# A change to a kernel

A Trainium2 kernel in raw Bass. Each change is traced through the code before it is run; then its result is given, and at the end why.

## The inputs

From the reference program:

~~~python
kernel_name = 'mk_metaformer_d1_conv_nhwc256_r4_212c16'
~~~

The reference program's inputs, by name, type and shape:

~~~text
x: float32 [8, 16, 16, 64]
L0_conv_w_in: float32 [64, 64]
L0_conv_b_in: float32 [64]
L0_conv_dw_kernel: float32 [3, 3, 1, 64]
L0_conv_dw_bias: float32 [64]
L0_conv_ln_gamma: float32 [64]
L0_conv_ln_beta: float32 [64]
L0_conv_w_off: float32 [64, 144]
L0_conv_b_off: float32 [144]
L0_conv_w_mask: float32 [64, 72]
L0_conv_b_mask: float32 [72]
L0_conv_w_out: float32 [64, 64]
L0_conv_b_out: float32 [64]
L0_ffn_Wr: float32 [64, 8]
L0_ffn_br: float32 [8]
L0_ffn_ln_g: float32 [8, 64]
L0_ffn_ln_b: float32 [8, 64]
L0_ffn_W1: float32 [8, 64, 256]
L0_ffn_b1: float32 [8, 256]
L0_ffn_W2: float32 [8, 256, 64]
L0_ffn_b2: float32 [8, 64]
~~~

## The kernel

This version passes the check below. Parts that the changes do not touch are left out, as marked.

~~~python
from contextlib import ExitStack
import concourse.bass as bass
from concourse import mybir
F32 = mybir.dt.float32
F16 = mybir.dt.float16
ALU = mybir.AluOpType
ACT = mybir.ActivationFunctionType
AX = mybir.AxisListType
P = 128
B, H, W, C = 8, 16, 16, 64
G, K2 = 8, 9
GC = C // G
Q = G // 2
S = G * K2
TILES = B * H * W // P
PAIRS = B // 2
TP = TILES // PAIRS
HW = H * W
CELLS, LOC = 4, 5
KC = H * CELLS
NV = GC * 2 * LOC
NP = Q * K2
TR = 4
NG = NP // TR
PB = 6
NBK = NP // PB
WC = 3
SC = S // WC
E, HID = 8, 256
HC = HID // P
HR = 4
DR = 3
W_SCALE = 2.0 ** 8
V_SCALE = 2.0 ** 6
Z_SCALE = 2.0 ** 8
W1_SCALE = 2.0 ** 6
X_SCALE = 2.0 ** 6
LINKS = 41
BR = 33
NR = 97
PE_AT = {"samples_t": 1, "project_out": 3, "router_t": 9, "router": 11, "experts_t": 12, "outputs_t": 28,
         "input_t": 4, "convolve": 6, "project_in": 7, "conv_t": 14, "offsets": 16,
         "expert_in": [18, 19, 20, 21, 22, 23, 24, 25] + [26, 27, 28, 29, 30, 31, 32, 33],
         "expert_out": [21, 21, 22, 23, 24, 25, 26, 27] + [30, 30, 31, 31, 32, 33, 34, 35],
         "bias_1": [2, 4, 6, 8]}
ACT_AT = {"samples_out": 2, "z_out": 10, "router_exp": 16, "zn_out": 13, "outputs_out": 27,
          "pad_image": 5, "block_diagonal": 8, "conv_gelu": 15, "tap_exp": 20, "hat_x_abs": 21, "hat_x": 21,
          "hidden": [20, 20, 21, 22, 23, 24, 25, 26] + [27, 28, 29, 30, 31, 32, 33, 34],
          "row_abs": [23, 25, 27, 30], "row_hat": [24, 26, 28, 31], "row_high": [24, 26, 29, 32],
          "w1_high": [9, 11, 13],
          "row_abs_0": [-1, -1, 4, 12], "row_hat_0": [-1, -1, 5, 13], "row_high_0": [-1, -1, 6, 14]}
DVE_AT = {"input_moments": 0, "input_norm": 2, "input_low": 4, "conv_moments": 5, "image_low": 7, "conv_norm": 8, "coordinates": 12,
          "cells": 13, "row_distance": [14, 15, 16, 17], "tap_weights": 18,
          "residual": 3, "inner_norm": 5, "zn_norm": 7, "zn_low": 9, "route": 9, "expert_weights": 11, "combine": 19,
          "row_distance_0": [-1, -1, -1, 3], "bias_1": [2, 3, 4, 6], "w1_scale": 6, "w1_low": 9}
POOL_AT = {"rstd0": 1, "rstd1": 5, "rstd2": 2, "rstd3": 3, "hat_low": [8, 9, 10, 11],
           "hat_low_0": [-1, 1, 3, 6]}
TAP_SUM_AT = [2, 3, 4, 5]
def first(i):
    return isinstance(i, int) and i == 0
def last(i):
    return isinstance(i, int) and i == PAIRS - 1
CI = {}
_at = 0
for _name, _n in (("ident", P), ("ubase", S), ("vbase", 2 * S), ("pix", H), ("loc", LOC), ("thr", CELLS - 1),
                  ("before", E * E), ("mhalf", 4)):
    CI[_name] = (_at, _at + _n)
    _at += _n
NCONST = _at
def build(nc, x, affine, taps, biases, vectors, W1, b1, W2, b2, table, out):
    x_d = x.rearrange("b h w c -> (b h w) c").rearrange("(t p) c -> p t c", p=P)
    out_d = out.rearrange("b h w c -> (b h w) c").rearrange("(t p) c -> p t c", p=P)
    with ExitStack() as ctx:
        def sb(name, shape, dtype=F32):
            return ctx.enter_context(nc.sbuf_tensor(name, shape, dtype))
        def bank(name):
            return ctx.enter_context(nc.psum_tensor(name, [P, 512], F32))
        def sem(name):
            return ctx.enter_context(nc.semaphore(name))
        const = sb("const", [P, NCONST])
        x_tok = sb("x_tok", [P, TILES, C])
        aff = sb("aff", [C + 1, 2 * C + 3 * S + E])
        w_in_s = aff[0:C, 0:C]
        w_out_s = aff[:, C:2 * C]
        w_om = aff[:, 2 * C:2 * C + 3 * S]
        w_r = aff[:, 2 * C + 3 * S:]
        dw_high = sb("dw_high", [P, K2, C], F16)
        dw_low = sb("dw_low", [C, K2, C], F16)
        w_in_high = sb("w_in_high", [P, C], F16)
        w_in_low = sb("w_in_low", [C, C], F16)
        bias_raw = sb("bias_raw", [1, 2, C])
        bias = sb("bias", [BR, 2, C], F16)
        ones = sb("ones", [BR, P], F16)
        inside = sb("inside", [BR, H, CELLS], F16)
        vec = sb("vec", [C, 2 + E + E * (C + 1)])
        gam = vec[:, 0:1]
        bet = vec[:, 1:2]
        lng_t = vec[:, 2:2 + E]
        lnb_col = vec[:, 2 + E:].rearrange("c (e m) -> c e m", e=E)
        w1_high = sb("w1_high", [P, E * HID], F16)
        w1_low = sb("w1_low", [NR, E * HID], F16)
        w2_s = sb("w2_s", [P, E * HC, C])
        b2_bc = sb("b2_bc", [P, E * C])
        ident = const[:, CI["ident"][0]:CI["ident"][1]]
        before = const[:, CI["before"][0]:CI["before"][1]]
        mhalf = const[:, CI["mhalf"][0]:CI["mhalf"][1]]
        pix = const[:, CI["pix"][0]:CI["pix"][1]].unsqueeze(1)
        loc = const[:, CI["loc"][0]:CI["loc"][1]].unsqueeze(1)
        thr = const[:, CI["thr"][0]:CI["thr"][1]].unsqueeze(1)
        ubase = const[:, CI["ubase"][0]:CI["ubase"][1]].rearrange("p (q k g) -> p q k g", q=Q, g=2)
        vbase = [const[:, CI["vbase"][0] + h * S:CI["vbase"][0] + (h + 1) * S]
                 .rearrange("p (q k g) -> p q k g", q=Q, g=2) for h in range(2)]
        ln_sum = [sb(f"ln_sum{n}", [P, TP]) for n in range(4)]
        ln_mean = [sb(f"ln_mean{n}", [P, TP]) for n in range(4)]
        ln_ss = [sb(f"ln_ss{n}", [P, TP]) for n in range(4)]
        ln_var = [sb(f"ln_var{n}", [P, TP]) for n in range(4)]
        ln_rstd = [sb(f"ln_rstd{n}", [P, TP]) for n in range(4)]
        ln_xc = [sb(f"ln_xc{n}", [P, TP, C]) for n in range(4)]
        ln_sq = sb("ln_sq", [P, TP, C])
        x_in = sb("x_in", [P, TP, C])
        xn = sb("xn", [P, TP, C])
        xpad = sb("xpad", [P, 3, 2, H + 2, W], F16)
        x1n = sb("x1n", [P, TP, C])
        x1_t = sb("x1_t", [C + 1, TP * P])
        v_hi = sb("v_hi", [P, B, Q, GC, 2, LOC], F16)
        v_lo = sb("v_lo", [P, B, Q, GC, 2, LOC], F16)
        u = sb("u", [P, TP, S])
        v = sb("v", [P, TP, S])
        mx = sb("mx", [P, TP, G])
        es = sb("es", [P, TP, S])
        ex = es
        esum = sb("esum", [P, TP * Q, 2])
        rsum = sb("rsum", [P, TP * Q, 2])
        mask = es[:].rearrange("p t s -> p (t s)")
        past = sb("past", [P, TP * S, CELLS + 1])
        cell = sb("cell", [P, TP * S])
        uloc = cell
        dl = sb("dl", [P, TP * S, LOC])
        dv = [sb(f"dv{r}", [P, S, H]) for r in range(DR)]
        onehot = sb("onehot", [P, 2, TP * S, CELLS])
        hat_y = sb("hat_y", [P, 2, TP * S, H])
        hat_part = hat_y[:].rearrange("p o s y -> p o (s y)").bitcast(F16).rearrange("p o (n h) -> p o n h", h=2)
        wx = sb("wx", [P, 2, TP * NP, 2 * LOC])
        wk = [sb(f"wk{r}", [P, SC, H, CELLS]) for r in range(2)]
        wk_t = [sb(f"wk_t{r}", [P, TR, P]) for r in range(3)]
        prod = [sb(f"prod{r}", [P, NP, GC, 2 * LOC]) for r in range(2)]
        dw_bc, dw_h, dw_l = (prod[0][:, :, :, :].rearrange("p n c l -> p (n c l)")[:, i * K2 * C:(i + 1) * K2 * C]
                             .rearrange("p (k c) -> p k c", c=C) for i in range(3))
        samp = sb("samp", [P, TP, G, GC])
        samp_t = sb("samp_t", [C + 1, TP * P])
        x2 = sb("x2", [P, TP, C])
        out_s = x_tok
        z = sb("z", [P, TP, C])
        zn = sb("zn", [P, TP, C])
        z_t = samp_t
        zn_both = sb("zn_both", [P, TP * P], F16)
        zn_high = sb("zn_high", [NR, TP * P], F16)
        lg = sb("lg", [P, TP, E])
        lmax = sb("lmax", [P, TP])
        le = sb("le", [P, TP, E])
        lx = sb("lx", [P, TP, E])
        cmp_gt = sb("cmp_gt", [P, TP, E, E])
        cmp_eq = sb("cmp_eq", [P, TP, E, E])
        rank = sb("rank", [P, TP, E])
        rank_eq = sb("rank_eq", [P, TP, E])
        top = sb("top", [P, TP, E])
        ptop = sb("ptop", [P, TP, E])
        psm = sb("psm", [P, TP])
        prs = sb("prs", [P, TP])
        wexp = sb("wexp", [P, TP, E])
        h_all = sb("h_all", [P, HR, HC, 2 * P])
        h_t = [h_all[:, r, :, :] for r in range(HR)]
        w1_raw = h_all[0:C, :, :, :].rearrange("p r a n -> p (r a n)")
        bias_1 = h_all[C:C + 1, :, :, :].rearrange("p r a n -> p (r a n)")
        y_sb = sb("y_sb", [P, E // 2, 2 * P])
        yb = sb("yb", [P, 2 * E, C])
        ysum = sb("ysum", [P, 2, C])
        tr_ps = [bank(f"tr_ps{r}") for r in range(2)]
        ga_ps = [bank(f"ga_ps{r}") for r in range(2)]
        m_ps = [bank(f"m_ps{r}") for r in range(4)]
        s_x = sem("s_x")
# ... lines 182 to 199 left out
        s_xhi = sem("s_xhi")
        s_xpad = sem("s_xpad")
        s_conv = sem("s_conv")
        s_vps = sem("s_vps")
        s_vblk = sem("s_vblk")
# ... lines 205 to 250 left out
        N_X, N_TAB, N_WA, N_WD = 16, 16, 16 * 4, 16 * 4
        block = ctx.enter_context(nc.Block())
        @block.sync
        def _(sp):
# ... lines 255 to 260 left out
            sp.dma_start(w1_raw, W1).then_inc(s_wd, 16)
            sp.dma_start(bias_1, b1).then_inc(s_wd, 16)
            sp.dma_start(w2_s[:].rearrange("p a c -> p (a c)"), W2).then_inc(s_wd, 16)
            sp.dma_start(b2_bc[:], b2.to_broadcast([P, E * C])).then_inc(s_wd, 16)
# ... lines 265 to 269 left out
        def _(pool):
# ... lines 271 to 288 left out
            def rstd(n, count):
                pool.wait_ge(s_var[n], count)
                pool.tensor_tensor(ln_rstd[n][:], ln_var[n][:], mhalf, ALU.pow).then_inc(s_rstd[n], 1)
            def hat_low(a, t):
                pool.wait_ge(s_haty, TP * a + t + 1)
                words = hat_part[:, bass.ds(a % 2, 1), t * (S * H):(t + 1) * (S * H), :]
                pool.tensor_tensor(words[:, :, :, 0].rearrange("p o n -> p (o n)"), dv[t % DR][:].rearrange("p s y -> p (s y)"),
                                   words[:, :, :, 1].rearrange("p o n -> p (o n)"), ALU.subtract).then_inc(s_hlo, 1)
            def body(j, has_a, has_d):
                for c in range(TP * WC):
# ... lines 299 to 304 left out
                    pool.tensor_tensor(wk[c % 2][:],
# ... lines 306 to 309 left out
                                       ALU.mult).then_inc(s_wk, 1)
                    if c == POOL_AT["rstd0"] and has_a:
                        rstd(0, j + 2)
                    if c == POOL_AT["rstd2"] and has_d:
                        rstd(2, j)
                    if c == POOL_AT["rstd1"] and has_a:
                        rstd(1, j + 2)
                    if c == POOL_AT["rstd3"] and has_d:
                        rstd(3, j)
                    for t in range(TP):
                        if first(j) and c == POOL_AT["hat_low_0"][t]:
                            hat_low(0, t)
                        if has_a and c == POOL_AT["hat_low"][t]:
                            hat_low(j + 1, t)
            rstd(1, 1)
            hat_low(0, 0)
            body(0, True, False)
            with pool.Fori(1, PAIRS - 1) as j:
# ... lines 328 to 332 left out
        def _(dve):
            chain = [0, 0]
            def link(ins):
                chain[1] += 1
                ins.then_inc(s_chain, 1)
                dve.wait_ge(s_chain, chain[0] + chain[1])
            def moments(n, src, eps, read=None):
                link(dve.tensor_reduce(ln_sum[n][:], src, axis=AX.X, op=ALU.add))
                link(dve.tensor_scalar(ln_mean[n][:], ln_sum[n][:], 1.0 / C, None, ALU.mult))
                ins = dve.tensor_tensor(ln_xc[n][:], src, ln_mean[n][:].unsqueeze(2).to_broadcast([P, TP, C]), ALU.subtract)
                if read is None:
                    link(ins)
                else:
                    ins.then_inc(read[0], 1)
                    dve.wait_ge(read[0], read[1])
                link(dve.tensor_tensor(ln_sq[:], ln_xc[n][:], ln_xc[n][:], ALU.mult))
                link(dve.tensor_reduce(ln_ss[n][:], ln_sq[:], axis=AX.X, op=ALU.add))
                dve.tensor_scalar(ln_var[n][:], ln_ss[n][:], 1.0 / C, eps, ALU.mult, ALU.add).then_inc(s_var[n], 1)
            def normalise(n, dst, count, done):
                dve.wait_ge(s_rstd[n], count)
                dve.tensor_tensor(dst, ln_xc[n][:], ln_rstd[n][:].unsqueeze(2).to_broadcast([P, TP, C]),
                                  ALU.mult).then_inc(done, 1)
            def input_moments(a):
                link(dve.tensor_copy(x_in[:], x_tok[:, bass.ds(a * TP, TP), :]))
                moments(0, x_in[:], 1e-6)
            def input_low(a):
                dve.wait_ge(s_xhi, a + 1)
                src = m_ps[0][0:C, :].rearrange("c (i y x) -> c i y x", i=2, y=H)
                for dx in range(3):
                    lo, hi = max(0, 1 - dx), min(W, W + 1 - dx)
                    ins = dve.tensor_tensor(xpad[C:P, dx, :, 1:H + 1, lo:hi], src[:, :, :, lo + dx - 1:hi + dx - 1],
                                            xpad[0:C, dx, :, 1:H + 1, lo:hi], ALU.subtract)
                ins.then_inc(s_xpad, 1)
            def conv_moments(a):
                dve.wait_ge(s_conv, a + 1)
                moments(1, m_ps[2][:, 0:TP * C].rearrange("p (t c) -> p t c", c=C), 1e-6 * X_SCALE ** 2, (s_conv_rd, a + 1))
            def om_tile(t):
                return m_ps[2 + t // 2][:, 256 * (t % 2):256 * (t % 2) + 3 * S]
            def image_low(a):
                dve.wait_ge(s_vblk, a + 1)
                for i in range(2):
                    for g in range(2):
                        src = m_ps[3 - 3 * i][g * KC:(g + 1) * KC, 0:LOC * C].rearrange("p (l q g c) -> p g q c l", l=LOC, q=Q, g=2)
                        lo, hi = (v[g * KC:(g + 1) * KC, bass.ds(2 * a + i, 1), :, :, g, :]
                                  .rearrange("p o q c l -> p (o q) c l") for v in (v_lo, v_hi))
                        ins = dve.tensor_tensor(lo, src[:, g, :, :, :], hi, ALU.subtract)
                ins.then_inc(s_vlo, 1)
# ... lines 380 to 409 left out
            def row_distance(a, t):
                if t >= DR or not first(a):
                    dve.wait_ge(s_hlo, TP * a + (t - DR if t >= DR else 0) + (1 if t >= DR else 0))
                dve.tensor_tensor(dv[t % DR][:], v[:, t, :].unsqueeze(2).to_broadcast([P, S, H]),
                                  pix.to_broadcast([P, S, H]), ALU.subtract).then_inc(s_dv, 1)
            def tap_weights(a):
                dve.wait_ge(s_ex, a + 1)
                exv = ex[:].rearrange("p t (q k g) -> p (t q) k g", q=Q, g=2)
                link(dve.tensor_reduce(esum[:], exv.rearrange("p q k g -> p q g k"), axis=AX.X, op=ALU.add))
                link(dve.reciprocal(rsum[:], esum[:]))
                link(dve.tensor_tensor(mask.rearrange("p (q k g) -> p q k g", k=K2, g=2), exv,
                                       rsum[:].unsqueeze(2).to_broadcast([P, TP * Q, K2, 2]), ALU.mult))
                dve.wait_ge(s_hx, a + 1)
                dve.tensor_tensor(wx[:, bass.ds(a % 2, 1), :, :].rearrange("p o n (g l) -> p (o n g) l", l=LOC),
                                  dl[:], mask.unsqueeze(2).to_broadcast([P, TP * S, LOC]),
                                  ALU.mult).then_inc(s_wx, 1)
            def weigh(j, t, n):
                dve.wait_ge(s_ga, j * (TP * NG) + t * NG + -(-(n + 1) * PB // TR))
                dve.tensor_tensor(
                    prod[t % 2][:, n * PB:(n + 1) * PB, :, :],
                    ga_ps[n % 2][:, 0:PB * NV].rearrange("p (n c l) -> p n c l", n=PB, c=GC),
                    wx[:, bass.ds(j % 2, 1), t * NP + n * PB:t * NP + (n + 1) * PB, :].rearrange("p o n l -> p (o n) l")
                    .unsqueeze(2).to_broadcast([P, PB, GC, 2 * LOC]), ALU.mult).then_inc(s_ga_rd, 1)
            def tap_sum(j, t, q):
                dve.wait_ge(s_ga_rd, j * (TP * NBK) + t * NBK + TAP_SUM_AT[q] + 1)
                if t == 0 and q == 0 and not first(j):
                    dve.wait_ge(s_sT, j)
                ins = dve.tensor_reduce(
                    samp[:, t, 2 * q:2 * q + 2, :],
                    prod[t % 2][:, q * K2:(q + 1) * K2, :, :].rearrange("p k c (g l) -> p g c k l", g=2),
                    axis=AX.XY, op=ALU.add)
                if t == TP - 1 and q == Q - 1:
                    ins.then_inc(s_samp, 1)
            def add_bias_1(q):
                n = slice(q * 512, (q + 1) * 512)
                dve.wait_ge(s_lnb_ps, q + 1)
                dve.tensor_tensor(bias_1[:, n], m_ps[1][C:C + 1, :], bias_1[:, n], ALU.add).then_inc(s_bias, 1)
            def scale_w1():
                dve.wait_ge(s_lnb_ps, HR)
                for e in range(E):
                    ins = dve.tensor_scalar(w1_raw[:, e * HID:(e + 1) * HID], w1_raw[:, e * HID:(e + 1) * HID],
                                            lng_t[:, e:e + 1], W1_SCALE, ALU.mult, ALU.mult)
                ins.then_inc(s_w1s, 1)
            def low_w1():
                dve.wait_ge(s_w1h, 3)
                dve.wait_ge(s_bias, HR)
                dve.tensor_tensor(w1_low[0:C, :], w1_raw, w1_high[0:C, :], ALU.subtract)
                dve.scalar_tensor_tensor(w1_low[NR - 1:NR, :], bias_1, W1_SCALE, w1_low[C:C + 1, :],
                                         ALU.mult, ALU.subtract).then_inc(s_w1, 1)
            def residual(d, weighed=None):
                dve.wait_ge(s_proj, d + 1)
                if last(d):
                    dve.wait_ge(s_out, 2 * d)
                else:
                    dve.wait_ge(s_ga_rd, weighed)
                dve.tensor_tensor(x2[:], m_ps[1][:, 0:TP * C].rearrange("p (t c) -> p t c", c=C),
                                  x_tok[:, bass.ds(d * TP, TP), :], ALU.add).then_inc(s_x2, 1)
                dve.wait_ge(s_x2, d + 1)
                moments(2, x2[:], 1e-5)
            def inner_norm(d):
                normalise(2, z[:], d + 1, s_z)
                dve.wait_ge(s_z, d + 1)
                moments(3, z[:], 1e-5)
            def zn_low(d):
                dve.wait_ge(s_znt, d + 1)
                dve.scalar_tensor_tensor(zn_both[C:P, :], m_ps[0][0:C, :], Z_SCALE, zn_both[0:C, :],
                                         ALU.mult, ALU.subtract).then_inc(s_znl, 1)
# ... lines 477 to 495 left out
            def expert_weights(d):
                dve.wait_ge(s_lx, d + 1)
                link(dve.tensor_tensor(ptop[:], lx[:], top[:], ALU.mult))
                link(dve.tensor_reduce(psm[:], ptop[:], axis=AX.X, op=ALU.add))
                link(dve.reciprocal(prs[:], psm[:]))
                link(dve.tensor_tensor(wexp[:], ptop[:], prs[:].unsqueeze(2).to_broadcast([P, TP, E]), ALU.mult))
            def combine(d, i):
                dve.wait_ge(s_yt, 2 * d + i + 1)
                for t in range(2):
                    ins = dve.tensor_tensor(yb[:, t * E:(t + 1) * E, :],
                                            m_ps[2 + t][:, :].rearrange("p (e c) -> p e c", c=C),
                                            b2_bc[:].rearrange("p (e c) -> p e c", c=C), ALU.add)
                ins.then_inc(s_y_rd, 1)
                dve.wait_ge(s_y_rd, 2 * d + i + 1)
                wv = wexp[:, 2 * i:2 * i + 2, :].rearrange("p t e -> p (t e)").unsqueeze(2)
                link(dve.tensor_tensor(yb[:], yb[:],
                                       wv.to_broadcast([P, 2 * E, C]), ALU.mult))
                link(dve.tensor_reduce(ysum[:], yb[:].rearrange("p (t e) c -> p t c e", e=E), axis=AX.X, op=ALU.add))
                dve.tensor_tensor(out_s[:, bass.ds(d * TP + 2 * i, 2), :], ysum[:], x2[:, 2 * i:2 * i + 2, :], ALU.add).then_inc(s_out, 1)
            def body(j, has_a, has_d):
                dve.wait_ge(s_wx, j + 1)
                for m in range(TP * NBK):
                    if has_a:
                        if m == DVE_AT["input_moments"]:
                            input_moments(j + 1)
                        if m == DVE_AT["input_norm"]:
                            normalise(0, xn[:], j + 2, s_xn)
                        if m == DVE_AT["input_low"]:
                            input_low(j + 1)
                        if m == DVE_AT["conv_moments"]:
                            conv_moments(j + 1)
                        if m == DVE_AT["image_low"]:
                            image_low(j + 1)
                        if m == DVE_AT["conv_norm"]:
                            normalise(1, x1n[:], j + 2, s_x1n)
                        if m == DVE_AT["coordinates"]:
                            coordinates(j + 1)
                        if m == DVE_AT["cells"]:
                            cells(j + 1)
                        for t in range(TP):
                            if m == DVE_AT["row_distance"][t]:
                                row_distance(j + 1, t)
                            if first(j) and m == DVE_AT["row_distance_0"][t]:
                                row_distance(0, t)
                        if m == DVE_AT["tap_weights"]:
                            tap_weights(j + 1)
                    if has_d:
                        if m == DVE_AT["residual"]:
                            residual(j - 1, j * (TP * NBK) + m)
                        if m == DVE_AT["inner_norm"]:
                            inner_norm(j - 1)
                        if m == DVE_AT["zn_norm"]:
                            normalise(3, zn[:], j, s_zn)
                        if m == DVE_AT["zn_low"]:
                            zn_low(j - 1)
                        if m == DVE_AT["route"]:
                            route(j - 1)
                        if m == DVE_AT["expert_weights"]:
                            expert_weights(j - 1)
                        if m == DVE_AT["combine"]:
                            combine(j - 1, 0)
                    if first(j):
                        for q in range(HR):
                            if m == DVE_AT["bias_1"][q]:
                                add_bias_1(q)
                        if m == DVE_AT["w1_scale"]:
                            scale_w1()
                        if m == DVE_AT["w1_low"]:
                            low_w1()
                    weigh(j, m // NBK, m % NBK)
                    for q in range(Q):
                        if m % NBK == TAP_SUM_AT[q]:
                            tap_sum(j, m // NBK, q)
                if has_d:
                    combine(j - 1, 1)
            dve.wait_ge(s_x, N_X)
            input_moments(0)
            dve.wait_ge(s_tab, N_TAB)
            dve.wait_ge(s_wa, N_WA)
            dve.tensor_scalar(dw_h, dw_bc, X_SCALE, None, ALU.mult)
            dve.tensor_scalar(w_in_s, w_in_s, V_SCALE, None, ALU.mult)
            dve.tensor_scalar(bias_raw[:, 0, :], bias_raw[:, 0, :], X_SCALE, None, ALU.mult)
            link(dve.tensor_scalar(bias_raw[:, 1, :], bias_raw[:, 1, :], V_SCALE, None, ALU.mult))
            for half in range(2):
                rows = slice(half * C, (half + 1) * C)
                dve.tensor_tensor(dw_high[rows, :, :], ident[rows, rows].unsqueeze(1).to_broadcast([C, K2, C]),
                                  dw_h[rows, :, :], ALU.mult)
                dve.tensor_copy(w_in_high[rows, :], w_in_s)
            dve.wait_ge(s_zero, 1)
            link(dve.tensor_copy(bias[0:1, :, :], bias_raw[:]))
            dve.tensor_tensor(dw_l[0:C, :, :], ident[0:C, 0:C].unsqueeze(1).to_broadcast([C, K2, C]),
                              dw_h[0:C, :, :], ALU.mult)
            dve.tensor_tensor(w_in_low[:], w_in_s, w_in_high[0:C, :], ALU.subtract)
            link(dve.tensor_tensor(bias[BR - 1:BR, :, :], bias_raw[:], bias[0:1, :, :], ALU.subtract))
            dve.tensor_tensor(dw_low[:], dw_l[0:C, :, :], dw_high[0:C, :, :], ALU.subtract).then_inc(s_dwd, 1)
            normalise(0, xn[:], 1, s_xn)
            input_low(0)
            conv_moments(0)
            dve.wait_ge(s_zero, 2)
            image_low(0)
            normalise(1, x1n[:], 1, s_x1n)
            coordinates(0)
            row_distance(0, 0)
            cells(0)
            row_distance(0, 1)
            tap_weights(0)
            row_distance(0, 2)
            body(0, True, False)
            before_loop, chain[1] = chain[1], 0
            with dve.Fori(1, PAIRS - 1) as j:
                chain[0] = (j - 1) * LINKS + before_loop
                body(j, True, True)
            assert chain[1] == LINKS, chain[1]
            chain[0], chain[1] = before_loop + (PAIRS - 2) * LINKS, 0
            body(PAIRS - 1, False, True)
            residual(PAIRS - 1)
            inner_norm(PAIRS - 1)
            normalise(3, zn[:], PAIRS, s_zn)
            zn_low(PAIRS - 1)
            route(PAIRS - 1)
            expert_weights(PAIRS - 1)
            combine(PAIRS - 1, 0)
            combine(PAIRS - 1, 1)
        @block.scalar
        def _(act):
            act.wait_ge(s_zero, 1)
            act.wait_ge(s_wa, N_WA)
            def pad_image(a):
                act.wait_ge(s_xnT, a + 1)
                if not first(a):
                    act.wait_ge(s_vps, a)
                src = m_ps[0][0:C, :].rearrange("c (i y x) -> c i y x", i=2, y=H)
                for dx in range(3):
                    lo, hi = max(0, 1 - dx), min(W, W + 1 - dx)
                    ins = act.copy(xpad[0:C, dx, :, 1:H + 1, lo:hi], src[:, :, :, lo + dx - 1:hi + dx - 1])
                ins.then_inc(s_xhi, 1)
            def block_diagonal(a):
                act.wait_ge(s_vps, a + 1)
                for i in range(2):
                    for g in range(2):
                        src = m_ps[3 - 3 * i][g * KC:(g + 1) * KC, 0:LOC * C].rearrange("p (l q g c) -> p g q c l", l=LOC, q=Q, g=2)
                        ins = act.copy(v_hi[g * KC:(g + 1) * KC, bass.ds(2 * a + i, 1), :, :, g, :]
                                       .rearrange("p o q c l -> p (o q) c l"), src[:, g, :, :, :])
                ins.then_inc(s_vblk, 1)
            def conv_gelu(a):
                act.wait_ge(s_x1nT, a + 1)
                act.activation(x1_t[0:C, :], m_ps[0][0:C, :], ACT.Gelu, bias=bet, scale=gam).then_inc(s_x1t, 1)
            def tap_exp(a):
                act.wait_ge(s_es, a + 1)
                act.activation(ex[:], es[:], ACT.Exp).then_inc(s_ex, 1)
            def hat_x_abs(a):
                act.wait_ge(s_dl, a + 1)
                act.activation(dl[:], dl[:], ACT.Abs).then_inc(s_absl, 1)
            def hat_x(a):
                act.wait_ge(s_absl, a + 1)
                act.activation(dl[:], dl[:], ACT.Relu, bias=1.0 / (W_SCALE * V_SCALE), scale=-1.0 / (W_SCALE * V_SCALE)).then_inc(s_hx, 1)
            def row_abs(a, t):
                act.wait_ge(s_dv, a * TP + t + 1)
                act.activation(dv[t % DR][:], dv[t % DR][:], ACT.Abs).then_inc(s_absv, 1)
            def row_hat(a, t):
                act.wait_ge(s_absv, a * TP + t + 1)
                act.activation(dv[t % DR][:], dv[t % DR][:], ACT.Relu, bias=W_SCALE, scale=-W_SCALE).then_inc(s_hat, 1)
            def row_high(a, t):
                act.wait_ge(s_hat, a * TP + t + 1)
                if t == 0 and not first(a):
                    act.wait_ge(s_wk, (a - 1) * (TP * WC))
                act.copy(hat_part[:, bass.ds(a % 2, 1), t * (S * H):(t + 1) * (S * H), 1].rearrange("p o n -> p (o n)"),
                         dv[t % DR][:].rearrange("p s y -> p (s y)")).then_inc(s_haty, 1)
            def samples_out(d):
                act.wait_ge(s_sT, d + 1)
                act.copy(samp_t[0:C, :], m_ps[1][0:C, :]).then_inc(s_st, 1)
            def z_out(d):
                act.wait_ge(s_zT, d + 1)
                act.copy(z_t[0:C, :], m_ps[1][0:C, :]).then_inc(s_zt, 1)
            def zn_out(d):
                act.wait_ge(s_znT, d + 1)
                act.activation(zn_high[0:C, :], m_ps[0][0:C, :], ACT.Copy, scale=Z_SCALE)
                act.activation(zn_both[0:C, :], m_ps[0][0:C, :], ACT.Copy, scale=Z_SCALE).then_inc(s_znt, 1)
            def router_exp(d):
                act.wait_ge(s_le, d + 1)
                act.activation(lx[:], le[:], ACT.Exp).then_inc(s_lx, 1)
            def hidden(d, n):
                act.wait_ge(s_h, d * (2 * E) + n + 1)
                if n >= HR or last(d):
                    act.wait_ge(s_y_mm, d * (2 * E) + n - HR + 1)
                act.activation(h_t[n % HR][:].rearrange("p a n -> p (a n)"), m_ps[n % 2][:, :], ACT.Gelu,
                               scale=1.0 / (W1_SCALE * Z_SCALE)).then_inc(s_ht, 1)
            def high_w1(n):
                if n < 2:
                    act.wait_ge(s_w1s, 1)
                    act.copy(w1_high[n * C:(n + 1) * C, :], w1_raw).then_inc(s_w1h, 1)
                else:
                    act.wait_ge(s_bias, HR)
                    act.activation(w1_low[C:C + 1, :], bias_1, ACT.Copy, scale=W1_SCALE).then_inc(s_w1h, 1)
            def outputs_out(d, i):
                act.wait_ge(s_y_mm, d * (2 * E) + (i + 1) * E)
                if i == 1 or last(d):
                    act.wait_ge(s_yt, 2 * d + i)
                for b in range(2):
                    ins = act.copy(y_sb[:, 2 * b:2 * b + 2, :].rearrange("p e n -> p (e n)"), m_ps[2 + b][:, :])
                ins.then_inc(s_ysb, 1)
            def body(j, has_a, has_d):
                for n in range(TP * NG):
                    act.wait_ge(s_tr, j * (TP * NG) + n + 1)
                    if n >= 3 or not first(j):
                        act.wait_ge(s_ga, j * (TP * NG) + n - 2)
                    act.copy(wk_t[n % 3][:], tr_ps[n % 2][:, :].rearrange("p (n m) -> p n m", n=TR)).then_inc(s_wkt, 1)
                    if has_d:
                        if n == ACT_AT["samples_out"]:
                            samples_out(j - 1)
                        if n == ACT_AT["z_out"]:
                            z_out(j - 1)
                        if n == ACT_AT["router_exp"]:
                            router_exp(j - 1)
                        if n == ACT_AT["zn_out"]:
                            zn_out(j - 1)
                    if has_a:
                        if n == ACT_AT["pad_image"]:
                            pad_image(j + 1)
                        if n == ACT_AT["block_diagonal"]:
                            block_diagonal(j + 1)
                        if n == ACT_AT["conv_gelu"]:
                            conv_gelu(j + 1)
                        if n == ACT_AT["tap_exp"]:
                            tap_exp(j + 1)
                        if n == ACT_AT["hat_x_abs"]:
                            hat_x_abs(j + 1)
                        if n == ACT_AT["hat_x"]:
                            hat_x(j + 1)
                        for t in range(TP):
                            if first(j) and n == ACT_AT["row_abs_0"][t]:
                                row_abs(0, t)
                            if first(j) and n == ACT_AT["row_hat_0"][t]:
                                row_hat(0, t)
                            if first(j) and n == ACT_AT["row_high_0"][t]:
                                row_high(0, t)
                            if n == ACT_AT["row_abs"][t]:
                                row_abs(j + 1, t)
                            if n == ACT_AT["row_hat"][t]:
                                row_hat(j + 1, t)
                            if n == ACT_AT["row_high"][t]:
                                row_high(j + 1, t)
                    if first(j):
                        for i in range(3):
                            if n == ACT_AT["w1_high"][i]:
                                high_w1(i)
                    if has_d:
                        for unit in range(2 * E):
                            if n == ACT_AT["hidden"][unit]:
                                hidden(j - 1, unit)
                        if n == ACT_AT["outputs_out"]:
                            outputs_out(j - 1, 0)
                if has_d:
                    outputs_out(j - 1, 1)
            pad_image(0)
            act.wait_ge(s_zero, 2)
            block_diagonal(0)
            conv_gelu(0)
            tap_exp(0)
            row_abs(0, 0)
            row_hat(0, 0)
            row_high(0, 0)
            hat_x_abs(0)
            hat_x(0)
            row_abs(0, 1)
            row_hat(0, 1)
            row_high(0, 1)
            body(0, True, False)
            with act.Fori(1, PAIRS - 1) as j:
                body(j, True, True)
            body(PAIRS - 1, False, True)
            samples_out(PAIRS - 1)
            z_out(PAIRS - 1)
            zn_out(PAIRS - 1)
            router_exp(PAIRS - 1)
            for n in range(2 * E):
                if n == E:
                    outputs_out(PAIRS - 1, 0)
                hidden(PAIRS - 1, n)
            outputs_out(PAIRS - 1, 1)
        @block.tensor
        def _(pe):
            pe.wait_ge(s_tab, N_TAB)
            pe.wait_ge(s_wa, N_WA)
            pe.wait_ge(s_dwd, 1)
            def transposes(src, dst):
                for t in range(TP):
                    if t == 0:
                        ins = pe.transpose(dst[:, 0:P], src[:, 0:2, :].rearrange("p t c -> p (t c)"), ident)
                    else:
                        ins = pe.transpose(dst[0:C, t * P:(t + 1) * P], src[:, t, :], ident)
                return ins
            def input_t(a):
                pe.wait_ge(s_xn, a + 1)
                transposes(xn, m_ps[0]).then_inc(s_xnT, 1)
            def convolve(a):
                pe.wait_ge(s_xpad, a + 1)
                for t in range(TP):
                    y0 = (t % 2) * (H // 2)
                    acc = m_ps[2][:, t * C:(t + 1) * C]
                    for k in range(K2):
                        dy, dx = k // 3, k % 3
                        px = xpad[:, dx, t // 2, y0 + dy:y0 + dy + H // 2, :].rearrange("c y x -> c (y x)")
                        pe.matmul(acc, px, dw_high[:, k, :], start=(k == 0), stop=False)
                        pe.matmul(acc, px[0:C, :], dw_low[:, k, :], start=False, stop=False)
                    ins = pe.matmul(acc, ones[:], bias[:, 0, :], start=False, stop=True)
                ins.then_inc(s_conv, 1)
            def project_in(a):
                for i in range(2):
                    for l in range(LOC):
                        px = xpad[:, min(l, 1), i, 1:H + 1, :].rearrange("c y x -> c (y x)")[:, max(l - 1, 0)::CELLS]
                        there = (ones[:, 0:KC] if l else inside[:].rearrange("r y x -> r (y x)"))
                        for g in range(2):
                            acc = m_ps[3 - 3 * i][g * KC:(g + 1) * KC, l * C:(l + 1) * C]
                            pe.matmul(acc, px, w_in_high[:], start=True, stop=False)
                            pe.matmul(acc, px[0:C, :], w_in_low[:], start=False, stop=False)
                            ins = pe.matmul(acc, there, bias[:, 1, :], start=False, stop=True)
                ins.then_inc(s_vps, 1)
            def conv_t(a, d=None):
                if d is not None:
                    pe.wait_ge(s_znl, d + 1)
                pe.wait_ge(s_x1n, a + 1)
                pe.wait_ge(s_vlo, a + 1)
                transposes(x1n, m_ps[0]).then_inc(s_x1nT, 1)
            def offsets(a):
                pe.wait_ge(s_x1t, a + 1)
                for t in range(TP):
                    ins = pe.matmul(m_ps[2 + t // 2][:, 256 * (t % 2):256 * (t % 2) + 3 * S],
                                    x1_t[:, t * P:(t + 1) * P], w_om, start=True, stop=True)
                ins.then_inc(s_om, 1)
            def transpose_weights(j, n):
                e = n % NG
                per = NG // WC
                c = (n // NG) * WC + e // per
                if e % per == 0:
                    pe.wait_ge(s_wk, j * (TP * WC) + c + 1)
                if n >= 2 or not first(j):
                    pe.wait_ge(s_wkt, j * (TP * NG) + n - 1)
                src = wk[c % 2][:].rearrange("p (n g) y x -> p n (g y x)", g=2)
                for i in range(TR):
                    ins = pe.transpose(tr_ps[n % 2][:, i * P:(i + 1) * P], src[:, (e % per) * TR + i, :], ident)
                ins.then_inc(s_tr, 1)
            def gather(j, n):
                pe.wait_ge(s_wkt, j * (TP * NG) + n + 1)
                t, e = n // NG, n % NG
                for i in range(TR):
                    p = e * TR + i
                    bk = t * NBK + p // PB
                    if p % PB == 0 and (bk >= 2 or not first(j)):
                        pe.wait_ge(s_ga_rd, j * (TP * NBK) + bk - 1)
                    v_h, v_l = (v[:, bass.ds(2 * j + t // 2, 1), p // K2, :, :, :].rearrange("p b c g l -> p (b c g l)")
                                for v in (v_hi, v_lo))
                    w_l, w_h = (wk_t[n % 3][:, i, :].bitcast(F16)[:, h::2] for h in range(2))
                    for w, v, st, sp in ((w_h, v_h, True, False), (w_h, v_l, False, False), (w_l, v_h, False, True)):
                        ins = pe.matmul(ga_ps[bk % 2][:, (p % PB) * NV:(p % PB + 1) * NV], w, v, start=st, stop=sp)
                ins.then_inc(s_ga, 1)
            def samples_t(d):
                pe.wait_ge(s_samp, d + 1)
                transposes(samp[:].rearrange("p t g c -> p t (g c)"), m_ps[1]).then_inc(s_sT, 1)
            def project_out(d):
                pe.wait_ge(s_st, d + 1)
                for t in range(TP):
                    ins = pe.matmul(m_ps[1][:, t * C:(t + 1) * C], samp_t[:, t * P:(t + 1) * P], w_out_s,
                                    start=True, stop=True)
                ins.then_inc(s_proj, 1)
            def router_t(d):
                pe.wait_ge(s_z, d + 1)
                transposes(z, m_ps[1]).then_inc(s_zT, 1)
            def router(d):
                pe.wait_ge(s_zt, d + 1)
                for t in range(TP):
                    ins = pe.matmul(m_ps[1][:, t * E:(t + 1) * E], z_t[:, t * P:(t + 1) * P], w_r, start=True, stop=True)
                ins.then_inc(s_lg, 1)
            def experts_t(d, images):
                pe.wait_ge(s_vlo, images)
                pe.wait_ge(s_zn, d + 1)
                transposes(zn, m_ps[0]).then_inc(s_znT, 1)
            def bias_product(q):
                if q == 0:
                    pe.wait_ge(s_wd, N_WD)
                else:
                    pe.wait_ge(s_bias, q)
                for i in range(2):
                    e = 2 * q + i
                    ins = pe.matmul(m_ps[1][0:C + 1, i * HID:(i + 1) * HID], lnb_col[:, e, :],
                                    w1_raw[:, e * HID:(e + 1) * HID], start=True, stop=True)
                ins.then_inc(s_lnb_ps, 1)
            def expert_in(d, n):
                if n == 0:
                    pe.wait_ge(s_znl, d + 1)
                if n == 1:
                    pe.wait_ge(s_lg_rd, d + 1)
                if n >= 2:
                    pe.wait_ge(s_ht, d * (2 * E) + n - 1)
                i, e = n // E, n % E
                for a in range(HC):
                    c0 = e * HID + a * P
                    pe.matmul(m_ps[n % 2][:, a * 2 * P:(a + 1) * 2 * P], w1_high[:, c0:c0 + P],
                              zn_both[:, i * 2 * P:(i + 1) * 2 * P], start=True, stop=False)
                    ins = pe.matmul(m_ps[n % 2][:, a * 2 * P:(a + 1) * 2 * P], w1_low[:, c0:c0 + P],
                                    zn_high[:, i * 2 * P:(i + 1) * 2 * P], start=False, stop=True)
                ins.then_inc(s_h, 1)
            def expert_out(d, n, last_es):
                i, e = n // E, n % E
                pe.wait_ge(s_ht, d * (2 * E) + n + 1)
                if n == 0:
                    pe.wait_ge(s_es, last_es)
                if n == E:
                    pe.wait_ge(s_y_rd, 2 * d + 1)
                rows, c0 = (e % 2) * C, (e // 2 % 2) * 2 * P
                for a in range(HC):
                    ins = pe.matmul(m_ps[2 + e // 4][rows:rows + C, c0:c0 + 2 * P], w2_s[:, e * HC + a, :],
                                    h_t[n % HR][:, a, :], start=(a == 0), stop=(a == HC - 1))
                ins.then_inc(s_y_mm, 1)
            def outputs_t(d, i):
                pe.wait_ge(s_ysb, 2 * d + i + 1)
                for t in range(2):
                    for e in range(E // 2):
                        ins = pe.transpose(m_ps[2 + t][:, e * P:(e + 1) * P], y_sb[:, e, t * P:(t + 1) * P], ident)
                ins.then_inc(s_yt, 1)
            def body(j, has_a, has_d):
                for n in range(TP * NG):
                    transpose_weights(j, n)
                    if n > 0:
                        gather(j, n - 1)
                    elif not first(j):
                        gather(j - 1, TP * NG - 1)
                    if has_d:
                        if n == PE_AT["samples_t"]:
                            samples_t(j - 1)
                        if n == PE_AT["project_out"]:
                            project_out(j - 1)
                        if n == PE_AT["router_t"]:
                            router_t(j - 1)
                        if n == PE_AT["router"]:
                            router(j - 1)
                        if n == PE_AT["experts_t"]:
                            experts_t(j - 1, j + 2 if has_a else PAIRS)
                    if first(j):
                        for q in range(HR):
                            if n == PE_AT["bias_1"][q]:
                                bias_product(q)
                    if has_a:
                        if n == PE_AT["input_t"]:
                            input_t(j + 1)
                        if n == PE_AT["convolve"]:
                            convolve(j + 1)
                        if n == PE_AT["project_in"]:
                            project_in(j + 1)
                        if n == PE_AT["conv_t"]:
                            conv_t(j + 1, j - 1 if has_d else None)
                        if n == PE_AT["offsets"]:
                            offsets(j + 1)
                    if has_d:
                        for unit in range(2 * E):
                            if n == PE_AT["expert_in"][unit]:
                                expert_in(j - 1, unit)
                            if n == PE_AT["expert_out"][unit]:
                                expert_out(j - 1, unit, j + 2 if has_a else PAIRS)
                        if n == PE_AT["outputs_t"]:
                            outputs_t(j - 1, 0)
                if has_d:
                    outputs_t(j - 1, 1)
            input_t(0)
            convolve(0)
            project_in(0)
            conv_t(0)
            pe.wait_ge(s_zero, 2)
            offsets(0)
            body(0, True, False)
            pe.wait_ge(s_w1, 1)
# ... lines 967 to 969 left out
            gather(PAIRS - 1, TP * NG - 1)
            samples_t(PAIRS - 1)
            project_out(PAIRS - 1)
            router_t(PAIRS - 1)
            router(PAIRS - 1)
            experts_t(PAIRS - 1, PAIRS)
            for i in range(2):
                for n in range(E + 2):
                    if n < E:
                        expert_in(PAIRS - 1, i * E + n)
                    if n >= 2:
                        expert_out(PAIRS - 1, i * E + n - 2, PAIRS)
                outputs_t(PAIRS - 1, i)
def layout(inputs):
    import numpy as np
# ... lines 985 to 1020 left out
def kernel(**inputs):
# ... lines 1022 to 1027 left out
    for name, a in layout(inputs).items():
        a = _np.ascontiguousarray(a)
        arrays[f"in_{name}"] = a
        args.append(nc.dram_tensor(f"in_{name}", a.shape, _mybir.dt.from_np(a.dtype), kind="ExternalInput").ap())
    args.append(nc.dram_tensor("out_dram", (B, H, W, C), F32, kind="ExternalOutput").ap())
# ... lines 1033 to 1036 left out
~~~

## The check

Each version is built for the chip and then run in the instruction-level simulator with its race detector on. The run must end, and the outputs must be finite and agree with the reference within bounds. A version can fail by a data race, a semaphore race, a deadlock, NaN or inf, wrong values, a read of memory that it has not written, or a refusal by the build. The simulator fills memory that was never written with NaN and refuses most reads of bytes that still belong to an earlier tile.

## Change 1, to the kernel above

~~~diff
--- before.py
+++ after.py
@@ -38,11 +38,11 @@
 LINKS = 41
 BR = 33
 NR = 97
-PE_AT = {"samples_t": 1, "project_out": 3, "router_t": 9, "router": 11, "experts_t": 12, "outputs_t": 28,
-         "input_t": 4, "convolve": 6, "project_in": 7, "conv_t": 14, "offsets": 16,
+PE_AT = {"samples_t": 1, "project_out": 4, "router_t": 9, "router": 11, "experts_t": 12, "outputs_t": 28,
+         "input_t": 4, "convolve": 8, "project_in": 7, "conv_t": 14, "offsets": 16,
          "expert_in": [18, 19, 20, 21, 22, 23, 24, 25] + [26, 27, 28, 29, 30, 31, 32, 33],
          "expert_out": [21, 21, 22, 23, 24, 25, 26, 27] + [30, 30, 31, 31, 32, 33, 34, 35],
-         "bias_1": [2, 4, 6, 8]}
+         "bias_1": [3, 5, 7, 9]}
 ACT_AT = {"samples_out": 2, "z_out": 10, "router_exp": 16, "zn_out": 13, "outputs_out": 27,
           "pad_image": 5, "block_diagonal": 8, "conv_gelu": 15, "tap_exp": 20, "hat_x_abs": 21, "hat_x": 21,
           "hidden": [20, 20, 21, 22, 23, 24, 25, 26] + [27, 28, 29, 30, 31, 32, 33, 34],
@@ -53,7 +53,7 @@
           "cells": 13, "row_distance": [14, 15, 16, 17], "tap_weights": 18,
           "residual": 3, "inner_norm": 5, "zn_norm": 7, "zn_low": 9, "route": 9, "expert_weights": 11, "combine": 19,
           "row_distance_0": [-1, -1, -1, 3], "bias_1": [2, 3, 4, 6], "w1_scale": 6, "w1_low": 9}
-POOL_AT = {"rstd0": 1, "rstd1": 5, "rstd2": 2, "rstd3": 3, "hat_low": [8, 9, 10, 11],
+POOL_AT = {"rstd0": 1, "rstd1": 5, "rstd2": 2, "rstd3": 4, "hat_low": [8, 9, 10, 11],
            "hat_low_0": [-1, 1, 3, 6]}
 TAP_SUM_AT = [2, 3, 4, 5]
 def first(i):
@@ -624,6 +624,7 @@
                 act.wait_ge(s_xnT, a + 1)
                 if not first(a):
                     act.wait_ge(s_vps, a)
+                    act.wait_ge(s_conv, a)
                 src = m_ps[0][0:C, :].rearrange("c (i y x) -> c i y x", i=2, y=H)
                 for dx in range(3):
                     lo, hi = max(0, 1 - dx), min(W, W + 1 - dx)
~~~

### Trace

1. The hunks, in order.
 - `PE_AT`: "project_out" 3→4 (PE writes `m_ps[1]`, increments `s_proj`). "convolve" 6→8 (reads `xpad`, writes `m_ps[2]`, increments `s_conv`), now behind "project_in" at 7 (reads `xpad`, writes `m_ps[3]` and `m_ps[0]`, increments `s_vps`). "bias_1" becomes 3, 5, 7, 9 (`m_ps[1]`, `s_lnb_ps`, `s_bias`).
 - `POOL_AT`: "rstd3" 3→4 (`ln_var[3]`, `s_var[3]`, `s_rstd[3]`).
 - `pad_image`: an added `act.wait_ge(s_conv, a)` when a is not 0.

2. The added ACT wait. `pad_image(1)` in body 0 waits for `s_conv` ≥ 1, which `convolve(0)` in the prologue supplies. In body 1, `pad_image(2)` waits for 2, supplied by body 0's n=8; in body 2, `pad_image(3)` waits for 3, supplied by body 1. All come from an earlier body, so no cycle arises. With convolve now last, this wait keeps ACT from overwriting `xpad` while the earlier convolution reads it.

3. "project_out" at 4. DVE `residual(j-1, ...)` sits at m=3 and waits for `s_proj`. Can PE reach n=4 without weigh 3? At n=4, `gather(j, 3)` covers p=12..15; p=12 starts bank 2 and waits for one weigh of this body. DVE has done weighs 0 to 2, and weigh 2 needs 5 gathers, the fifth (gather 4) being at n=5, where p=18 needs only two weighs. PE thus passes n=4 and n=5 freely.

4. "bias_1" in body 0. DVE m=2 waits for `s_lnb_ps` ≥ 1, from n=3; PE gets there with gather 2, which starts no bank. m=3 waits for 2, from n=5; gather 4 needs weighs 0 and 1, both done. m=4 waits for 3, from n=7; gather 6 (p=24, bank 4) needs weighs 0 to 2, and `s_bias` ≥ 2 comes from m=3. m=6 waits for 4, from n=9; `s_bias` ≥ 3 comes from m=4. ACT's `high_w1(0)` at n=9 waits for `scale_w1` at m=6, after copy 9 itself; weigh 5 needs gather 8, issued at n=9 from copy 8. This part does not hang.

5. "rstd3" at c=4. It waits for `s_var[3]` from `inner_norm` at m=5, which follows `conv_moments` at m=5. That waits for convolve at n=8. The printed position puts `rstd(3, j)` after Pool's wk chunk 4; PE first needs chunk 4 at n=12. So Pool waiting there does not hold n=8. `rstd1` at c=5 needs `s_var[1]`, also from m=5. DVE consumes `s_rstd[3]` at m=7, later. Pool's own wk slot waits are left out, but the two-slot ring is unchanged.

6. "convolve" at 8 and DVE progress. `conv_moments` at m=5 follows weigh 4, which needs 8 gathers; gather 7 is at n=8, before convolve in the body. Gather 7's p=30 starts bank 5 and needs weighs 0 to 3. No cycle.

7. What orders `project_in` at 7? Its body contains no `wait_ge`. It reads `px = xpad[:, min(l, 1), i, ...]` over all 128 partitions. In the old order the preceding `convolve` executed `pe.wait_ge(s_xpad, a + 1)` first, and PE's queue carried that to `project_in`. Now that wait is at n=8, after it. In the prologue `convolve(0)` still leads, so image pair 0 is covered.

8. Can another wait at or before n=7 cover it in body 0, a=1? `xpad[C:P]` is written by DVE `input_low(1)` at m=4, before weigh 4. PE at n=7 waits for `s_wkt` ≥ 7 and, through gather 6, `s_ga_rd` ≥ 3: weighs 0 to 2. `bias_product(2)` precedes `project_in` at n=7 and waits for `s_bias` ≥ 2, incremented at m=3. `input_t(1)` waits only for `s_xn`, from m=2. All of these precede m=4. `s_wkt` ≥ 7 means copy 6, which ACT issues after `pad_image(1)`; that concerns ACT's half, not DVE's. Nothing orders `input_low(1)` before `project_in(1)`.

9. The consequence is double. `project_in` reads `xpad[C:P]` while `input_low` writes it, and its i=1 products write `m_ps[0]` partitions 0–127, columns 0–319, while `input_low` reads `m_ps[0][0:C, :]`. The second pair is TensorE writing and VectorE reading one bank and quadrant, which the Trainium skill's PSUM page says needs a semaphore guard by bank and quadrant and otherwise raises a collision error. Bodies 1 and 2 repeat it: there the weigh count and `s_proj` progress also end before m=4.

10. Weighing: no hang was found, and no bytes are unwritten, since `xpad` holds pair 0 from the prologue. Stale projections and wrong values could follow, but the unordered accesses to `xpad` and `m_ps[0]` in body 0 exist on every schedule and come first. The forecast is a data race between `project_in(1)` and `input_low(1)`.

Verdict before the run: it fails with a data race (chance of passing: 3 in 100).

### Result

The version failed with a data race.

~~~text
RaceCondition: Single-core race (core 0)
WRITE(xpad) without proper synchronization with prior op READ(xpad) which is PE instruction #278, but this WRITE is only synchronized with PE instructions through #256.
Prior Instruction I-2836 :  PE Matmult out=[dt.float32@m_ps3_set+32768:[[512, 64], [1, 64]]] in=[dt.float16@w_in_high_set:[[64, 128], [1, 64]], dt.float16@xpad_set+16:[[1728, 128], [4, 64]]] start_tensor_calc=True stop_tensor_calc=False tile_size=(128, 64) tile_position=(0, 64) 
Current Instruction I-622 : DVE TensorTensor wait:S[s_xhi]>=2 out=[dt.float16@xpad_set+110609:[[1728, 64], [288, 2], [16, 16], [1, 15]]] in=[dt.float32@m_ps0_set:[[512, 64], [16, 32], [1, 15]], dt.float16@xpad_set+17:[[1728, 64], [288, 2], [16, 16], [1, 15]]] op=AluOpType.subtract 
~~~

## Trying a fix

Steps 7 to 9 found this. PE #278, I-2836, is the i=0, l=0, g=1 product of `project_in(1)`; I-622, waiting for `s_xhi` ≥ 2, is the dx=0 subtract of `input_low(1)`, ordered only behind PE #256. `project_in` must wait for `s_xpad` itself.

~~~diff
--- before.py
+++ after.py
@@ -803,4 +803,5 @@
                 ins.then_inc(s_conv, 1)
             def project_in(a):
+                pe.wait_ge(s_xpad, a + 1)
                 for i in range(2):
                     for l in range(LOC):
~~~

The wait puts both halves of `xpad` and the reads of `m_ps[0]` before `project_in`; `pad_image` already waits for both earlier PE readers. A cycle is the new risk: PE at n=7 now needs DVE m=4, behind weigh 3. That weigh needs gather 5 from n=6, `pad_image` needs n=4, and `s_proj` comes from n=4, so none closes. Left-out Pool waits leave a small risk. Chance of passing: 91 in 100.

The patched version passed the check.

The pass confirms that the missing order on `s_xpad` was the fault, and that the new wait closes no cycle in the simulator; the patched version was not run on a chip. The patch cures the fault and keeps every hunk of the change. It gives up the unsafe overlap of `project_in` with `input_low`; the wait in `convolve` is now redundant in the bodies, where `project_in` comes first, but the prologue still needs it, because `convolve(0)` runs before `project_in(0)`. No other printed place needs mending, and no hunk was tested alone.

## Why change 1 failed

The rule comes from the code and the message: a read and a write of the same bytes on two engines need a semaphore between them. Before the change, "convolve" at 6 executed the `s_xpad` wait ahead of `project_in` on the same queue. A chip would be harmed: PE could project stale `xpad[C:P]`, and the i=1 products may meet VectorE's read of `m_ps[0]`.

The trace in hindsight. Steps 7 and 8 decided it, and they hold when recounted: gather 6 needs weighs 0 to 2, and `bias_product(2)` needs `s_bias` from m=3. The counts in steps 3 and 6 and in the fix hold too: weighs 2, 4 and 3 need 5, 8 and 6 gathers. The result settles the race on `xpad`. The second pair in step 9, on `m_ps[0]`, was not reported; the same added wait orders it in the patched version. Step 5 leaves Pool's wk slot waits unread because those lines are left out; the passing run shows no hang from the moved "rstd3" in the simulator.

To carry over. When two stages on one engine queue swap places, list the waits that the first executed for both, and check that the stage now in front still has a wait covering each buffer and PSUM bank it touches.
